# A change to a kernel

A Trainium2 kernel in raw Bass. Each change is traced through the code before it is run; then its result is given, and at the end why.

## The inputs

From the reference program:

~~~python
kernel_name = 'mk_vit_tower_cls_d4_tok_img256_r4_d806f5'
~~~

The reference program's inputs, by name, type and shape:

~~~text
x: float32 [8, 1, 1024, 64]
cls_tok: float32 [1, 1, 64]
L0_tok_d_gamma_batched: float32 [1024, 1024]
L0_tok_Wq: float32 [64, 64]
L0_tok_bq: float32 [64]
L0_tok_Wk: float32 [64, 64]
L0_tok_bk: float32 [64]
L0_tok_Wv: float32 [64, 64]
L0_tok_bv: float32 [64]
L0_tok_Wo: float32 [64, 64]
L0_tok_bo: float32 [64]
L0_tok_prelu_a: float32 []
L0_attn_Wq: float32 [64, 256]
L0_attn_Wkv: float32 [64, 512]
L0_attn_Wout: float32 [256, 64]
L0_attn_bout: float32 [64]
L0_attn_Wg: float32 [64, 256]
L0_attn_bg: float32 [256]
L0_attn_lq1: float32 [16]
L0_attn_lk1: float32 [16]
L0_attn_lq2: float32 [16]
L0_attn_lk2: float32 [16]
L0_attn_ln_gamma: float32 [32]
L0_attn_ln_beta: float32 [32]
L0_ffn_attention_mask: float32 [8, 1, 1, 1024]
L0_ffn_wr: float32 [64, 1]
L0_ffn_br: float32 [1]
L0_ffn_w1: float32 [64, 256]
L0_ffn_b1: float32 [256]
L0_ffn_w2: float32 [256, 64]
L0_ffn_b2: float32 [64]
L1_attn_Wq_comp: float32 [64, 64]
L1_attn_Wkv_comp: float32 [64, 64]
L1_attn_Wqc: float32 [64, 48]
L1_attn_Wqr: float32 [64, 16]
L1_attn_Wkc: float32 [64, 48]
L1_attn_Wkr: float32 [64, 16]
L1_attn_Wv: float32 [64, 64]
L1_ffn_weight: float32 [1, 8, 64, 64]
L1_ffn_proj_w: float32 [8, 64]
L1_ffn_proj_b: float32 [8]
L1_ffn_scale: float32 [1, 1, 64]
L2_attn_qkv_w: float32 [64, 192]
L2_attn_qkv_b: float32 [192]
L2_attn_proj_w: float32 [64, 64]
L2_attn_proj_b: float32 [64]
L2_attn_rpb_table: float32 [127, 8]
L2_ffn_Wg: float32 [64, 8]
L2_ffn_bg: float32 [8]
L2_ffn_W1: float32 [8, 64, 256]
L2_ffn_b1: float32 [8, 256]
L2_ffn_W2: float32 [8, 256, 64]
L2_ffn_b2: float32 [8, 64]
L3_attn_Wq: float32 [64, 64]
L3_attn_Wk: float32 [64, 64]
L3_attn_Wv: float32 [64, 64]
L3_ffn_ln1_w: float32 [64]
L3_ffn_ln2_w: float32 [64]
L3_ffn_wq: float32 [64, 64]
L3_ffn_wk: float32 [32, 64]
L3_ffn_wv: float32 [32, 64]
L3_ffn_wo: float32 [64, 64]
L3_ffn_router_w: float32 [8, 64]
L3_ffn_w1: float32 [8, 170, 64]
L3_ffn_w2: float32 [8, 64, 170]
L3_ffn_w3: float32 [8, 170, 64]
~~~

## The kernel

This version passes the check below. Parts that the changes do not touch are left out, as marked.

~~~python
import math
from contextlib import ExitStack, contextmanager
import concourse.bass as bass
from concourse import mybir
B, T0, D = 8, 1024, 64
T = T0 + 1
PT, NT = 114, 9
TP = PT * NT
NC, CW = 3, 342
TPB = 8
LAMBDA_INIT = 0.8 - 0.6 * math.exp(-0.3)
CAPACITY = T // 2 - 1
# ... lines 13 to 18 left out
def build(nc, A, scratch, out, stop_after=LAST):
# ... lines 20 to 27 left out
    def step(*names):
        used = pool_sems[0:len(names)]
        with nc.Block() as block:
            yield (block, *used)
        nc.all_engine_barrier(sems_to_clear=range(used[0].num, used[-1].num + 1))
    def chain(eng, sem):
        count = [0]
        def link(ins):
            count[0] += 1
            ins.then_inc(sem, 1)
            eng.wait_ge(sem, count[0])
        return link
    with stack:
        PS = stack.enter_context(nc.psum_tensor("PS", [128, 8, 512], fp32))
        ident = sb("ident", [128, 128])
# ... lines 43 to 46 left out
        mask_cols = sb("mask_cols", [PT, TP])
        mask_diag = sb("mask_diag", [PT, CW])
        earlier = sb("earlier", [PT, 2 * TP], bf16)
        select_o = sb("select_o", [128, 128], bf16)
        fold = sb("fold", [128, D])
        minus_half = sb("minus_half", [PT, NT])
        ones_row = sb("ones_row", [1, PT])
        real_row = sb("real_row", [PT, 1])
        split1 = sb("split1", [24, 1])
        split2 = sb("split2", [24, 1])
        gammaT = sb("gammaT", [128, 8, T0])
        bias_q = sb("bias_q", [PT, 2, 8, RPB])
# ... lines 59 to 65 stand in the diff
                           ("lk", 64), ("lks", 64), ("lv", 64), ("gWq", 64), ("gWk", 64), ("gWv", 64), ("fq", 64),
                           ("fqs", 64), ("fk", 32), ("fks", 32), ("fv", 32), ("fo", 64), ("router", 8)):
            W[name] = sb("w_" + name, [64, cols])
        gate_w = sb("gate_w", [65, 24])
        aWout = sb("aWout", [128, 2, 64])
        aBout = sb("aBout", [1, 64])
        lam_in = sb("lam_in", [PT, 4, 16])
        lam = sb("lam", [PT, 12])
        ln_g = sb("ln_g", [PT, 32])
        ln_b = sb("ln_b", [PT, 32])
        prelu = sb("prelu", [64, 1])
# ... lines 77 to 79 left out
        rope = sb("rope", [64, 4, TP])
        wr_b = sb("wr_b", [65, PT])
        h = sb("h", [PT, NT, D])
        xn = sb("xn", [PT, NT, D])
        sq = sb("sq", [PT, NT, D])
        stat = sb("stat", [PT, 4, 72])
        xT = sb("xT", [65, TP])
        FA = sb("FA", [128, 2, TP])
        FB = sb("FB", [128, 2, TP])
        parts = sb("parts", [128, 3, 2 * TP], bf16)
        pair_buffers = [(sb("q_pair0", [128, 2, TP], bf16), sb("k_pair0", [128, 2, TP], bf16)),
              tuple(parts[:, s, :].rearrange("p (u n) -> p u n", u=2) for s in (0, 1)),
              tuple(FB[:, s, :].bitcast(bf16).rearrange("p (u n) -> p u n", u=2) for s in (0, 1))]
        vv = sb("vv", [PT, NT, 256])
        P = sb("P", [128, 4, TP])
        att = sb("att", [PT, NT, 256])
        att_rows = att[:, :, :].rearrange("p t n -> p (t n)")
        q65, k65 = att_rows[0:65, 0:TP], att_rows[0:65, TP:2 * TP]
        gates = sb("gates", [PT, NT, 256])
        tmp = sb("tmp", [PT, NT, 256])
# ... lines 100 to 103 left out
        stat_rows = sb("stat_rows", [12, 2, PT])
        b1_cols = sb("b1_cols", [128, 18])
        b2 = sb("b2", [8, D])
        b1_rows = tmp[0:18, 0, 0:128]
        routing_rows = tmp[0:8 * NT, 0, 0:PT]
        lg = sb("lg", [PT, 5, NT, 8])
        cmp8 = tmp[:, :, 0:64].rearrange("p t (a b) -> p t a b", b=8)
        tmp_pair = tuple(tmp[:, :, :].rearrange("p t n -> p (t n)").bitcast(bf16)[:, 2 * TP * s:2 * TP * s + 2 * TP].rearrange("p (u n) -> p u n", u=2) for s in (0, 1))
        wide_tiles = [rows[0:PT, CW * n:CW * n + CW] for rows, count in (
# ... lines 113 to 124 stand in the diff
                 (W["aWv"][:, :], A["L0_attn_Wkv"][:, 256:512]),
                 (W["aWg"][0:64, :], A["L0_attn_Wg"]), (W["aWg"][64:65, :], A["L0_attn_bg"]),
                 (W["wr"][0:64, :], A["L0_ffn_wr"]), (W["wr"][64:65, :], A["L0_ffn_br"]),
                 (W["rWg"][0:64, :], A["L2_ffn_Wg"]), (W["rWg"][64:65, :], A["L2_ffn_bg"]),
                 (W["qkv"][0:64, :], A["L2_attn_qkv_w"]), (W["qkv"][64:65, :], A["L2_attn_qkv_b"]),
                 (W["wproj"][0:64, :], A["L2_attn_proj_w"]), (W["wproj"][64:65, :], A["L2_attn_proj_b"]),
                 (W["cq"][:, :], A["L1_attn_Wq_comp"]), (W["ckv"][:, :], A["L1_attn_Wkv_comp"]),
                 (W["lq"][:, 0:48], A["L1_attn_Wqc"]), (W["lq"][:, 48:64], A["L1_attn_Wqr"]),
# ... lines 133 to 151 left out
        with step("weights_loaded", "zeroed", "made") as (block, weights_loaded, zeroed, made):
            @block.sync
            def _(sp):
                for dst, src in loads:
                    sp.dma_start(dst, src).then_inc(weights_loaded, 16)
                sp.wait_ge(weights_loaded, 16 * len(loads))
            @block.gpsimd
            def _(pool):
                cleared = [(t, 0.0) for t in (wsign, ident, ident_bf, flip, mask_q, mask_k, mask_diag, mask_cols, select_o)]
# ... lines 161 to 184 left out
        with step("made", "raised", "loaded", "stored") as (block, made, raised, loaded, stored):
# ... lines 186 to 189 left out
            def _(sp):
                sp.dma_start(raw[:, 0:RPB], A["rpbT"]).then_inc(loaded, 16)
                sp.dma_start(raw[:, RPB:2 * RPB], A["rpbT_flipped"]).then_inc(loaded, 16)
                sp.wait_ge(made, 11)
                sp.dma_start(scr_t[0], table).then_inc(stored, 16)
                sp.dma_start(scr_t[1], flipped).then_inc(stored, 16)
                sp.wait_ge(stored, 32)
            @block.vector
            def _(dve):
# ... lines 199 to 204 left out
                dve.wait_ge(loaded, 32)
# ... lines 206 to 211 left out
                link(nc.vector.tensor_scalar_mul(wr_b[:, :], wr_b[:, :], W["wr"][:, :]))
# ... lines 213 to 222 left out
            def _(act):
                act.wait_ge(made, 4)
                nc.scalar.activation(lam[:, 2:4], lam[:, 0:2], ACT.Exp).then_inc(raised, 1)
        with step("loaded", "split") as (block, loaded, split):
            whole = FB[0:24, :, :].rearrange("p a n -> p (a n)")
            @block.sync
            def _(sp):
                for half in range(2):
                    for part in range(3):
                        sp.dma_start(P[8 * part:8 * part + 8, half, 0:1024], A["L1_ffn_weightT"][:, 2048 * half:2048 * half + 1024]).then_inc(loaded, 16)
                        sp.dma_start(FA[8 * part:8 * part + 8, half, 0:1024], A["L1_ffn_weightT"][:, 2048 * half + 1024:2048 * half + 2048]).then_inc(loaded, 16)
                for tile in range(2):
                    for head in range(8):
                        q0 = 227 - PT * tile
                        sp.dma_start(bias_q[:, tile, head, :], diagonal(scr_t, 1, head, q0, RPB)).then_inc(loaded, 16)
                        k0 = 1 + T - 1 - PT * (7 + tile)
                        sp.dma_start(bias_k[:, tile, head, :], diagonal(scr_t, 0, head, k0, 128)).then_inc(loaded, 16)
                sp.wait_ge(loaded, 16 * (12 + 32))
            @block.vector
            def _(dve):
                dve.wait_ge(loaded, 16 * (12 + 32))
                link = chain(dve, split)
                for q, buf in enumerate((P[0:24, 0, 0:1024], FA[0:24, 0, 0:1024], P[0:24, 1, 0:1024], FA[0:24, 1, 0:1024])):
                    dst = wsign[0:24, 1024 * q:1024 * q + 1024]
# ... lines 247 to 253 left out
        with step("loaded_even", "loaded_odd", "transposed", "copied", "b1_turned") as (block, loaded_even, loaded_odd, transposed, copied, b1_turned):
            loaded = (loaded_even, loaded_odd)
            @block.sync
            def _(sp):
                for t in range(8):
                    if t >= 2:
                        sp.wait_ge(transposed, t - 1)
                    sp.dma_start(P[:, t % 2, 0:T0], A["L0_tok_d_gamma_batched"][128 * t:128 * t + 128, :]).then_inc(loaded[t % 2], 16)
# ... lines 262 to 273 left out
            def _(act):
                act.wait_ge(b1_turned, 1)
                nc.scalar.activation(b1_cols[:, :], PS[:, 7, 0:18], ACT.Copy).then_inc(b1_turned, 1)
                for t in range(8):
                    act.wait_ge(transposed, t + 1)
                    nc.scalar.activation(gammaT[:, :, 128 * t:128 * t + 128].rearrange("p (a s) n -> p a s n", a=2),
                                         PS[:, 2 * (t % 2):2 * (t % 2) + 2, :].rearrange("p a (s n) -> p a s n", n=128),
                                         ACT.Copy).then_inc(copied, 1)
        def feature_banks(groups, terms, consume):
            def unit(g, c):
                def fill(bank):
                    pairs = terms(g, c)
                    for n, (lhsT, rhs) in enumerate(pairs):
                        last = nc.tensor.matmul(bank[0:lhsT.shape[-1], 0:CW], lhsT, rhs, start=(n == 0), stop=(n == len(pairs) - 1))
                    return last
                return fill, lambda bank: consume(g, c, bank[:, 0:CW])
            return [unit(g, c) for g in range(groups) for c in range(NC)]
        def token_banks(width, terms, consume):
            per = min(512 // width, NT)
            def unit(t0, t1):
                def fill(bank):
                    for t in range(t0, t1):
                        pairs = terms(t)
                        for n, (lhsT, rhs) in enumerate(pairs):
                            last = nc.tensor.matmul(bank[0:PT, width * (t - t0):width * (t - t0 + 1)], lhsT, rhs, start=(n == 0), stop=(n == len(pairs) - 1))
                    return last
# ... lines 300 to 303 left out
            def _(pe):
                for n, (fill, _) in enumerate(units):
                    if n >= 8:
                        pe.wait_ge(consumed, n - 7)
                    fill(PS[:, n % 8, :]).then_inc(product, 1)
# ... lines 309 to 317 left out
                    def _(pool):
                        for ap in clear:
                            nc.gpsimd.memset(ap, 0.0).then_inc(cleared, 1)
# ... lines 321 to 324 left out
        def tile(ap, t):
            return ap[:, PT * t:PT * t + PT]
# ... lines 327 to 345 left out
                def _(pool):
                    pool.wait_ge(variance, 1)
                    nc.gpsimd.tensor_tensor(stat[:, 0, 0:NT], stat[:, 3, 0:NT], minus_half[:, :], ALU.pow).then_inc(rstd, 1)
        def to_features(src, rows, dst, pad=True, scale=None):
            with step("transposed", "copied") as (block, transposed, copied):
                @block.tensor
                def _(pe):
                    for g, s in enumerate(src):
                        for t in range(NT):
                            last = nc.tensor.transpose(PS[0:rows, 3 * g + t // 3, PT * (t % 3):PT * (t % 3) + PT], s[:, t, :],
                                                       ident[0:PT, 0:PT])
                            if t % 3 == 2:
                                last.then_inc(transposed, 1)
# ... lines 359 to 375 left out
        def store_stacked(x, rows, groups, scr, splits, scale=1.0, beside=()):
            flat = x[0:rows, 0:groups, :].rearrange("p g n -> p (g n)")
# ... lines 378 to 401 left out
        def stacked_attention(nh, d, scr_q, scr_k, shared_keys, width, shared_values, causal, bias, keys_each, pair_buffers, ring_tiles, combine):
            K = 6 * d
            G = 4
            halves, padded = False, K + 3 <= 64
# ... lines 406 to 468 left out
            with step("scores_a", "taken", "scores_b", "raised", "summed", "max_ready", "turn_full", "turn_free",
# ... lines 470 to 474 left out
                def _(sp):
                    def load(g):
                        buffers = of_group(g)
                        for u in range(G):
                            (q, k), base, col = place(buffers, u)
                            h = g * G + u
                            sp.dma_start(k[base:base + K, col, :], scr_k.rearrange("h r s n -> h (r s) n")[h // 2 if shared_keys else h]).then_inc(loaded[g % 2], 16)
                            sp.dma_start(by_chunk(q)[base:base + K, :, col, :], scr_q.rearrange("h r s n -> h (r s) n")[h]).then_inc(loaded[g % 2], 16)
# ... lines 483 to 521 left out
                def _(pe):
# ... lines 523 to 563 left out
                    def weigh(m):
# ... lines 565 to 587 left out
                    for v in range(NV + 1):
# ... lines 589 to 597 left out
                        unit = (v + 1) // G
# ... lines 599 to 607 left out
                def _(act):
# ... lines 609 to 613 left out
                    copied = 0
# ... lines 615 to 626 left out
                def _(dve):
# ... lines 628 to 632 left out
                    def take_turn(n):
                        _, _, kind, s = turns[n]
# ... lines 635 to 661 left out
                def _(dve):
                    nc.vector.tensor_scalar_mul(ap, ap, real_row[:, :]).then_inc(masked, 1)
# ... lines 664 to 666 left out
                def _(pool):
                    nc.gpsimd.memset(ap, 1.0).then_inc(done, 1)
        def experts(count, hidden, func, w1, b1, w3, w2, b2_all):
            F = hidden // 2
            per = 2 if w3 is not None else 1
            SLOTS, SHARES, LAG = 3, 6, 2
# ... lines 673 to 687 left out
            with step("transposed", "copied", "stored", "weights_in", "rows_in", "doubled", "hidden_ready", "activated", "weighted",
# ... lines 689 to 713 left out
                def _(pe):
                    def accumulator(c, j):
                        return PS[64 * j:64 * j + D, 6 + c % 2, 0:CW]
                    def first(n):
                        c, e = units[n]
                        for j in range(per):
                            m = per * n + j
                            bank = 2 * (m % SLOTS)
# ... lines 722 to 730 left out
                            nc.tensor.matmul(PS[0:F, bank + 1, 0:CW], w_in[64:128, e, F * j:F * j + F], x_high, start=True, stop=True).then_inc(hidden_ready, 1)
# ... lines 732 to 748 left out
                    nc.tensor.transpose(PS[0:count * NT, 7, 0:PT], wd[:, 0:count, :].rearrange("p e t -> p (e t)"), ident[0:PT, 0:PT]).then_inc(transposed, 1)
# ... lines 750 to 752 left out
                    pe.wait_ge(copied, 1)
# ... lines 754 to 763 left out
                def _(act):
                    if w3 is None:
                        nc.scalar.activation(high, xT[0:64, :], ACT.Copy).then_inc(doubled, 1)
                    for n, (c, e) in enumerate(units):
                        for j in range(2):
                            m = per * n + (j if w3 is not None else 0)
                            bank = 2 * (m % SLOTS) + (0 if w3 is not None else j)
# ... lines 771 to 773 left out
                            if b1 is not None:
                                nc.scalar.activation(hid(n, j), PS[0:F, bank, 0:CW], func, bias=b1[:, 2 * e + j:2 * e + j + 1]).then_inc(activated, 1)
                            else:
                                nc.scalar.activation(hid(n, j), PS[0:F, bank, 0:CW], func).then_inc(activated, 1)
                @block.gpsimd
                def _(pool):
                    if w3 is not None:
                        for n, (c, e) in enumerate(units):
                            pool.wait_ge(share_in[n % SHARES], 16 * (n // SHARES + 1))
                            if n >= 3:
                                pool.wait_ge(hidden_ready, 2 * (n - 3) + 2)
                            nc.gpsimd.tensor_tensor(high[:, CW * (n % 3):CW * (n % 3) + CW], chunk(xT[0:64], c), share(n)[0:64], ALU.mult).then_inc(doubled, 1)
                @block.vector
                def _(dve):
# ... lines 788 to 790 left out
                    def add_out(c):
                        dve.wait_ge(folded_out, c + 1)
                        tiles = PS[0:PT, 6 + c % 2, 0:3 * D].rearrange("p (t n) -> p t n", n=D)
                        nc.vector.tensor_tensor(h[:, 3 * c:3 * c + 3, :], h[:, 3 * c:3 * c + 3, :], tiles, ALU.add).then_inc(added, 1)
                    dve.wait_ge(transposed, 1)
                    nc.vector.tensor_copy(wd_rows[0:count * NT, :], PS[0:count * NT, 7, 0:PT]).then_inc(copied, 1)
                    for n, (c, e) in enumerate(units):
                        if w3 is None:
                            dve.wait_ge(share_in[n % SHARES], 16 * (n // SHARES + 1))
                        for j in range(2):
                            dve.wait_ge(activated, 2 * n + j + 1)
                            other = share(n)[0:F] if w3 is None else PS[0:F, 2 * ((per * n + j) % SLOTS) + 1, 0:CW]
                            nc.vector.tensor_tensor(hid(n, j), hid(n, j), other, ALU.mult).then_inc(weighted, 1)
# ... lines 804 to 810 left out
        def route_top2(weights, K, probabilities):
# ... lines 812 to 814 left out
            with step("linked", "shift_ready", "raised") as (block, linked, shift_ready, raised):
                @block.vector
                def _(dve):
# ... lines 818 to 833 left out
                    link(nc.vector.reduce_sum(chosen, cmp8[:, :, :, :], AX.X))
                    link(nc.vector.tensor_scalar(chosen, chosen, 2.0, None, ALU.is_lt))
                    link(nc.vector.tensor_tensor(chosen, chosen, value, ALU.mult))
                    link(nc.vector.reduce_sum(stat[:, 1, 0:NT], chosen, AX.X))
                    if probabilities:
                        link(nc.vector.tensor_scalar_add(stat[:, 1, 0:NT], stat[:, 1, 0:NT], 1e-9))
                    link(nc.vector.reciprocal(stat[:, 2, 0:NT], stat[:, 1, 0:NT]))
                    link(nc.vector.tensor_tensor(wd[:, :, :].rearrange("p e t -> p t e"), chosen, bcast(stat[:, 2, 0:NT], 8), ALU.mult))
                @block.scalar
# ... lines 843 to 947 stand in the diff
        def differential_attention():
            normed()
            x64 = xT[0:64]
            v = vv[:, :, :].rearrange("p t (h n) -> p t h n", n=32)
            set_ones(v[:, :, :, 31:32])
            def project(w, dst):
                return feature_banks(2, lambda g, c: [(W[w][:, 128 * g:128 * g + 128], chunk(x64, c))], copy_chunk([dst[:, 0, :], dst[:, 1, :]], 128))
            with step("product", "consumed") as (block, product, consumed):
                through_banks(block, product, consumed, project("aWq", FA), "scalar")
            to_values = token_banks(256, lambda t: [(tile(x64, t), W["aWv"][:, :])], lambda t0, t1, tiles: nc.scalar.activation(
                v[:, t0:t1, :, 0:31], tiles.rearrange("p t (h n) -> p t h n", n=32)[:, :, :, 0:31], ACT.Copy))
            to_gates = token_banks(256, lambda t: [(tile(xT, t), W["aWg"][:, :])],
                                   lambda t0, t1, tiles: nc.scalar.activation(gates[:, t0:t1, :], tiles, ACT.Sigmoid))
            store_stacked(FA, 128, 2, scr_qa, SPLITS_Q, scale=0.25, beside=project("aWk", FB) + to_values)
            store_stacked(FB, 128, 2, scr_ka, SPLITS_K)
            mask_pad_values(vv[:, NT - 1, :])
            def combine(dve, link, g, c, O, free):
# ... lines 965 to 968 left out
                nc.vector.tensor_tensor(weighed.rearrange("p (t u n) -> p t u n", t=3, u=4)[:, :, :, 0:31], O[:, :, :, 0:31], over(rec, 31), ALU.mult).then_inc(free[0], 1)
# ... lines 970 to 974 left out
            with step("linked", "variance", "deviation", "product", "consumed") as (block, linked, variance, deviation, product, consumed):
# ... lines 976 to 978 left out
                def _(pe):
                    for n, (fill, _) in enumerate(to_gates):
                        fill(PS[:, n, :]).then_inc(product, 1)
                @block.vector
                def _(dve):
# ... lines 984 to 987 left out
                    nc.vector.tensor_scalar(stat[:, 3, :], stat[:, 2, :], 1.0 / 32, 1e-5, ALU.mult, ALU.add).then_inc(variance, 1)
# ... lines 989 to 996 left out
                def _(act):
                    for n, (_, take) in enumerate(to_gates):
                        act.wait_ge(product, n + 1)
                        take(PS[:, n, :]).then_inc(consumed, 1)
                    act.wait_ge(variance, 1)
                    nc.scalar.activation(stat[:, 2, :], stat[:, 3, :], ACT.Sqrt).then_inc(deviation, 1)
            to_features([att[:, :, 0:128], att[:, :, 128:256]], 128, [FA[:, 0, :], FA[:, 1, :]], pad=False)
            token_products(64, lambda t: [(tile(FA[:, 0], t), aWout[:, 0, :]), (tile(FA[:, 1], t), aWout[:, 1, :]), (ones_row[:, :], aBout[:, :])], add_to_h)
        def mixture_of_depths():
            normed()
            with step("product", "copied", "linked") as (block, product, copied, linked):
                wb = P[0:PT, 0, :]
                @block.tensor
                def _(pe):
                    for c in range(NC):
                        last = nc.tensor.matmul(PS[0:PT, c, 0:CW], wr_b[:, :], chunk(xT, c), start=True, stop=True)
                    last.then_inc(product, 1)
                @block.scalar
                def _(act):
                    act.wait_ge(product, 1)
                    nc.scalar.activation(wb.rearrange("p (c n) -> p c n", n=CW), PS[0:PT, 0:3, 0:CW], ACT.Copy).then_inc(copied, 1)
                @block.vector
                def _(dve):
# ... lines 1020 to 1022 left out
                    dve.wait_ge(copied, 1)
# ... lines 1024 to 1036 left out
        def rotate(dst, main, swapped, rows, table, x, scale=1.0):
# ... lines 1038 to 1043 left out
                def _(dve):
                    link = chain(dve, linked)
                    link(nc.vector.tensor_tensor(dst, dst, FB[0:rows, 1, :], ALU.add))
                    if scale != 1.0:
                        link(nc.vector.tensor_scalar_mul(dst, dst, scale))
        def latent_attention():
# ... lines 1050 to 1061 left out
            with step("transposed", "copied") as (block, transposed, copied):
                @block.tensor
                def _(pe):
                    for t in range(NT):
                        last = nc.tensor.transpose(PS[0:1, t // 3, PT * (t % 3):PT * (t % 3) + PT], negmax[:, 0, t:t + 1], ident[0:PT, 0:PT])
                    last.then_inc(transposed, 1)
                @block.vector
                def _(dve):
                    dve.wait_ge(transposed, 1)
                    nc.vector.tensor_copy(q65[64:65, :].rearrange("p (c n) -> p c n", n=CW), PS[0:1, 0:3, 0:CW]).then_inc(copied, 1)
# ... lines 1072 to 1085 left out
                def _(dve):
                    for t in range(NT):
                        b0, nb = 3 * (t % 2), t // 3 + 1
                        dve.wait_ge(scores, t + 1)
                        nc.vector.tensor_reduce(negmax[:, 0, t:t + 1], PS[0:PT, b0:b0 + nb, 0:CW], AX.XY, ALU.max, negate=True).then_inc(taken, 1)
        def wide_values_pass():
            with step("scores", "raised", "summed", "linked") as (block, scores, raised, summed, linked):
# ... lines 1093 to 1095 left out
                def _(pe):
                    def weigh(j):
                        pe.wait_ge(raised, j + 1)
                        for t in range(j, NT):
                            last = nc.tensor.matmul(O(t), tile(P[0:PT, j % 2], t), vv[:, j, 0:65], start=(j == 0 and t in (0, 5)),
                                                    stop=(j == t), skip_group_check=True)
                        last.then_inc(summed, 1)
# ... lines 1103 to 1138 left out
        def binary_experts():
# ... lines 1140 to 1144 left out
                def _(dve):
                    nc.vector.memset(gate, 0.0).then_inc(cleared, 1)
# ... lines 1147 to 1150 left out
                def _(act):
                    for half in range(2):
                        nc.scalar.activation(signs[64 * half:64 * half + 64, :], xT[0:64, :], ACT.Sign).then_inc(signed, 1)
            pairs = D // 2
            with step("mixed", "signed", "multiplied", "summed", "scaled") as (block, mixed, signed, multiplied, summed, scaled):
                SLOTS = 4
# ... lines 1157 to 1176 left out
                def _(act):
                    for n in range(len(units)):
                        act.wait_ge(mixed, n + 1)
                        if n >= SLOTS:
                            act.wait_ge(multiplied, n - SLOTS + 1)
                        nc.scalar.activation(sgb[:, CW * (n % SLOTS):CW * (n % SLOTS) + CW], PS[:, 3 + n % SLOTS, 0:CW], ACT.Sign).then_inc(signed, 1)
                @block.vector
                def _(dve):
                    for n, (o, c) in enumerate(units):
                        dve.wait_ge(signed, n + 1)
                        if n >= SLOTS:
                            dve.wait_ge(summed, n - SLOTS + 1)
                        nc.vector.tensor_tensor(prb[:, CW * (n % SLOTS):CW * (n % SLOTS) + CW], sgb[:, CW * (n % SLOTS):CW * (n % SLOTS) + CW],
                                                chunk(signs, c), ALU.mult).then_inc(multiplied, 1)
                    dve.wait_ge(summed, len(units))
                    nc.vector.tensor_scalar_mul(q65[0:64, :].rearrange("p (c n) -> p c n", n=CW), PS[0:64, 0:3, 0:CW], bscale[:, :]).then_inc(scaled, 1)
            token_products(64, lambda t: [(tile(q65[0:64], t), ident[0:64, 0:64])], add_to_h)
        def relative_attention():
# ... lines 1195 to 1203 left out
            def combine(dve, link, g, c, O, free):
# ... lines 1205 to 1207 left out
                nc.vector.tensor_tensor(heads, O[:, :, :, 0:8], over(rec, 8), ALU.mult).then_inc(free[0], 1)
# ... lines 1209 to 1215 left out
        def column_attention():
# ... lines 1217 to 1224 left out
            with step("scores", "maxed", "raised", "divided", "summed", "linked") as (block, scores, maxed, raised, divided, summed, linked):
# ... lines 1226 to 1230 left out
                def _(pe):
                    def weigh(j):
                        pe.wait_ge(divided, j + 1)
                        for t in range(NT if j == 0 else j + 1):
                            last = nc.tensor.matmul(O(t), tile(P[0:PT, j % 2], t), vv[:, j, 0:64], start=(j == 0 and t in (0, TPB)), stop=(j == NT - 1),
                                                    skip_group_check=True)
                        last.then_inc(summed, 1)
                    for j in range(NT):
# ... lines 1239 to 1248 left out
                        last.then_inc(scores, 1)
# ... lines 1250 to 1253 left out
                def _(dve):
                    link = chain(dve, linked)
                    def divide(j):
                        dve.wait_ge(raised, j + 1)
                        link(nc.vector.reciprocal(stat[:, 1, j:j + 1], stat[:, 0, j:j + 1]))
                        nc.vector.tensor_scalar_mul(vv[:, j, 0:64], vv[:, j, 0:64], stat[:, 1, j:j + 1]).then_inc(divided, 1)
                    for j in range(NT):
                        b0, nb = 3 * (j % 2), banks(j)
                        dve.wait_ge(scores, j + 1)
# ... lines 1263 to 1267 left out
                    dve.wait_ge(summed, NT)
# ... lines 1269 to 1271 left out
                def _(act):
                    for j in range(NT):
                        b0, nb = 3 * (j % 2), banks(j)
                        act.wait_ge(maxed, j + 1)
                        if j >= 2:
                            act.wait_ge(summed, j - 1)
                        nc.scalar.activation(P[0:PT, j % 2, 0:CW * nb].rearrange("p (c n) -> p c n", n=CW), PS[0:PT, b0:b0 + nb, 0:CW], ACT.Exp,
                                             bias=negmax[:, 1, j:j + 1], scale=0.125, accum_out=stat[:, 0, j:j + 1]).then_inc(raised, 1)
        def grouped_block():
# ... lines 1281 to 1292 left out
            def combine(dve, link, g, c, O, free):
# ... lines 1294 to 1296 left out
                nc.vector.tensor_tensor(heads, O[:, :, :, 0:16], over(rec, 16), ALU.mult).then_inc(free[0], 1)
            stacked_attention(4, 16, scr_qc, scr_kc, True, 17, True, True, False, 2, pair_buffers[0:2], wide_tiles, combine)
            to_features([sq], 64, [xT[0:64, :]], pad=False)
            token_products(64, lambda t: [(tile(x64, t), W["fo"][:, :])],
                           lambda t0, t1, tiles: nc.vector.tensor_tensor(xn[:, t0:t1, :], xn[:, t0:t1, :], tiles, ALU.add))
            with step("added") as (block, added):
                @block.vector
                def _(dve):
                    nc.vector.tensor_tensor(h[:, :, :], h[:, :, :], xn[:, :, :], ALU.add).then_inc(added, 1)
            normalise(xn[:, :, :], tmp[:, :, 0:64], False, 1e-6)
            to_features([tmp[:, :, 0:64]], 64, [xT[0:64, :]], scale=rms2[:, :])
            route_top2(W["router"][:, :], 64, True)
# ... lines 1309 to 1316 stand in the diff
                @block.sync
                def _(sp):
                    full = NT - 1
                    sp.dma_start(out[:, 0:full * PT, :].rearrange("b (t p) d -> b p t d", p=PT)[b], h[:, 0:full, :]).then_inc(stored, 16)
                    sp.dma_start(out[:, full * PT:T, :][b], h[0:T - full * PT, full, :]).then_inc(stored, 16)
                    sp.wait_ge(stored, 32)
def diagonal(scr, which, head, first, width):
    base = scr[which, head]
    return bass.AP(base.tensor, base.offset + first - (PT - 1), [[1, PT], [1, width]])
def _layout(inputs):
# ... lines 1327 to 1353 left out
    half = lambda n: np.arange(n) ^ 8
# ... lines 1355 to 1378 left out
    arrays, A = {}, {}
    for name, a in _layout(inputs).items():
        arrays["in_" + name] = a
        A[name] = nc.dram_tensor("in_" + name, a.shape, _mybir.dt.from_np(a.dtype), kind="ExternalInput").ap()
# ... lines 1383 to 1392 left out
~~~

## The check

Each version is built for the chip and then run in the instruction-level simulator with its race detector on. The run must end, and the outputs must be finite and agree with the reference within bounds. A version can fail by a data race, a semaphore race, a deadlock, NaN or inf, wrong values, a read of memory that it has not written, or a refusal by the build. The simulator fills memory that was never written with NaN and refuses most reads of bytes that still belong to an earlier tile. The race detector takes semaphore waits and drains, with what follows from them, as order. Queue order serves between TensorE's matmuls and transposes, except in the row-tile case below; on another engine it does not order a compute instruction's write after an earlier compute instruction's read, whatever the distance. It also counts as data races, when nothing orders them, two engines on one PSUM bank and 32-partition quadrant, reads included; two matmuls from different row tiles of one tiling mode into one bank and quadrant; and two Pool instructions in which different Q7 cores both read or both write the same 16 partitions, the cores being counted from each operand's start partition. A wait on an engine's compute instruction covers its earlier compute instructions. Most reads of SBUF or PSUM bytes last written under another tensor's name are refused, padding included.

## Change 1, to the kernel above

~~~diff
--- before.py
+++ after.py
@@ -59,7 +59,7 @@
         bias_k = sb("bias_k", [PT, 2, 8, 128])
         wsign = sb("wsign", [128, 64 * 64], bf16)
         W = {}
-        for name, cols in (("tWq", 64), ("tWk", 64), ("tWv", 64), ("tWo", 64), ("aWg", 256), ("wr", 1), ("rWg", 8),
+        for name, cols in (("tWq", 128), ("tWk", 128), ("tWv", 64), ("tWo", 64), ("aWg", 256), ("wr", 1), ("rWg", 8),
                            ("qkv", 192), ("wproj", 64)):
             W[name] = sb("w_" + name, [65, cols])
         for name, cols in (("aWq", 256), ("aWk", 256), ("aWv", 256), ("cq", 64), ("ckv", 64), ("lq", 64), ("lqs", 64),
@@ -113,12 +113,12 @@
             (P[:, :, :].rearrange("p a n -> p (a n)"), 12), (gates[:, :, :].rearrange("p t n -> p (t n)"), 6),
             (tmp[:, :, :].rearrange("p t n -> p (t n)"), 6)) for n in range(count)]
         q114, k114 = att_rows[:, 0:TP], att_rows[:, TP:2 * TP]
-        x_tok = FB[:, 0, 0:8 * D].rearrange("p (t d) -> p t d", d=D)
         scr_qa, scr_ka, scr_qb, scr_kb, scr_qc, scr_kc, scr_t, scr_w = scratch
         def bcast(ap, n):
             return ap.unsqueeze(2).to_broadcast([ap.shape[0], ap.shape[1], n])
-        loads = [(W["tWq"][0:64, :], A["L0_tok_Wq"]), (W["tWq"][64:65, :], A["L0_tok_bq"]),
-                 (W["tWk"][0:64, :], A["L0_tok_Wk"]), (W["tWk"][64:65, :], A["L0_tok_bk"]),
+        loads = [(W["t" + n][0:64, half:half + 64], A["L0_tok_" + n]) for n in ("Wq", "Wk") for half in (0, 64)]
+        loads += [(W["tW" + n][64:65, half:half + 64], A["L0_tok_b" + n]) for n in "qk" for half in (0, 64)]
+        loads += [
                  (W["tWv"][0:64, :], A["L0_tok_Wv"]), (W["tWv"][64:65, :], A["L0_tok_bv"]),
                  (W["tWo"][0:64, :], A["L0_tok_Wo"]), (W["tWo"][64:65, :], A["L0_tok_bo"]),
                  (W["aWq"][:, :], A["L0_attn_Wq"]), (W["aWk"][:, :], A["L0_attn_Wkv"][:, 0:256]),
@@ -843,105 +843,206 @@
                 def _(act):
                     act.wait_ge(shift_ready, 1)
                     nc.scalar.activation(raised_, shifted, ACT.Exp).then_inc(raised, 1)
-        def tokeniser(b):
-            hT = FB[0:64, 1, :]
-            q, k, ret = FA[0:64, 0, 0:T0], FA[0:64, 1, 0:T0], q65
-            v = vv[:, :, 0:64]
-            vt = x_tok
-            with step("loaded", "transposed", "copied", "padded") as (block, loaded, transposed, copied, padded):
+        def tokenise():
+            flat = parts[:, :, :].rearrange("p a n -> p (a n)").bitcast(fp32)
+            x_in = [flat[:, 512 * e:512 * e + 512].rearrange("p (t d) -> p t d", d=D) for e in range(2)]
+            vt = [flat[:, 1024 + 512 * e:1536 + 512 * e].rearrange("p (t d) -> p t d", d=D) for e in range(2)]
+            xs = [xT[:, 0:T0], att_rows[0:65, 0:T0]]
+            qk2 = [(FA[:, 0, 0:T0], FA[:, 1, 0:T0]), (FB[:, 0, 0:T0], FB[:, 1, 0:T0])]
+            rets = [t[:, :, :].rearrange("p u n -> p (u n)").bitcast(fp32)[0:65, 0:T0] for t in pair_buffers[0]]
+            tmp_rows = tmp[:, :, :].rearrange("p t n -> p (t n)")
+            hTs = [tmp_rows[0:64, TP * e:TP * e + TP] for e in range(2)]
+            below = gates[:, :, :].rearrange("p t n -> p (t n)")[0:64, 0:512]
+            h_out = [h, xn]
+            X, Q, K, V, WO, H = range(6)
+            ON_ACT = (X, Q, K, H)
+            small = []
+            def slot(b, s):
+                ahead, behind = b + 1 < B, b >= 1
+                if s == 1 and ahead:
+                    return [(X, b + 1, 0), (X, b + 1, 1)]
+                if s == 2 and behind:
+                    return [(WO, b - 1, 0), (WO, b - 1, 1)]
+                if s == 3 and ahead:
+                    return [(Q, b + 1, 0), (Q, b + 1, 1)]
+                if s == 4 and behind:
+                    return [(H, b - 1, 0), (H, b - 1, 1)]
+                if s == 5 and ahead:
+                    return [(K, b + 1, 0), (K, b + 1, 1)]
+                if s == 6 and ahead:
+                    return [(V, b + 1, 0)]
+                return []
+            small += [(X, 0, 0), (X, 0, 1), (Q, 0, 0), (Q, 0, 1), (K, 0, 0), (K, 0, 1), (V, 0, 0)]
+            n_front = len(small)
+            for b in range(B):
+                for s in range(8):
+                    small += slot(b, s)
+            small += [(WO, B - 1, 0), (WO, B - 1, 1), (H, B - 1, 0), (H, B - 1, 1)]
+            by_act = [u for u in small if u[0] in ON_ACT]
+            by_dve = [u for u in small if u[0] not in ON_ACT]
+            with step("made", "x_even", "x_odd", "cls_in", "scores", "decayed", "summed", "ret_out", "filled", "act_took", "dve_took", "linked",
+                      "stored_even", "stored_odd") as (
+                    block, made, x_even, x_odd, cls_in, scores, decayed, summed, ret_out, filled, act_took, dve_took, linked, stored_even, stored_odd):
+                loaded, stored = (x_even, x_odd), (stored_even, stored_odd)
+                def wait_taken(eng, unit):
+                    if unit[0] in ON_ACT:
+                        eng.wait_ge(act_took, by_act.index(unit) + 1)
+                    else:
+                        eng.wait_ge(dve_took, by_dve.index(unit) + 1)
                 @block.sync
                 def _(sp):
-                    sp.dma_start(x_tok[:, :, :], A["x"].rearrange("b o (t p) d -> b (o p) t d", p=128)[b]).then_inc(loaded, 16)
-                    sp.dma_start(hT[:, 0:1], A["cls_tok"]).then_inc(loaded, 16)
+                    def load(b):
+                        sp.dma_start(x_in[b % 2], A["x"].rearrange("b o (t p) d -> b (o p) t d", p=128)[b]).then_inc(loaded[b % 2], 16)
+                    for e in range(2):
+                        sp.dma_start(hTs[e][:, 0:1], A["cls_tok"]).then_inc(cls_in, 16)
+                    load(0)
+                    load(1)
+                    for b in range(B):
+                        if b + 2 < B:
+                            wait_taken(sp, (X, b, 1))
+                            load(b + 2)
+                        wait_taken(sp, (H, b, 1))
+                        full = NT - 1
+                        sp.dma_start(out[b, 0:full * PT, :].rearrange("(t p) d -> p t d", p=PT), h_out[b % 2][:, 0:full, :]).then_inc(stored[b % 2], 16)
+                        sp.dma_start(out[b, full * PT:T, :], h_out[b % 2][0:T - full * PT, full, :]).then_inc(stored[b % 2], 16)
+                    for e in range(2):
+                        sp.wait_ge(stored[e], 32 * B // 2)
+                @block.gpsimd
+                def _(pool):
+                    for e in range(2):
+                        nc.gpsimd.memset(hTs[e][:, T:TP], 0.0).then_inc(made, 1)
+                        nc.gpsimd.memset(rets[e][64:65, :], 1.0).then_inc(made, 1)
+                    nc.gpsimd.memset(xs[1][64:65, :], 1.0).then_inc(made, 1)
                 @block.tensor
                 def _(pe):
-                    pe.wait_ge(loaded, 32)
-                    for t in range(8):
-                        last = nc.tensor.transpose(PS[0:64, t // 4, 128 * (t % 4):128 * (t % 4) + 128], x_tok[:, t, :], ident[:, :])
-                    last.then_inc(transposed, 1)
+                    def fill(n):
+                        kind, b, half = small[n]
+                        if n >= 3:
+                            wait_taken(pe, small[n - 3])
+                        bank = PS[:, 5 + n % 3, :]
+                        e, cols = b % 2, slice(512 * half, 512 * half + 512)
+                        if kind == X:
+                            if half == 0:
+                                pe.wait_ge(loaded[e], 16 * (b // 2 + 1))
+                            for t in range(4):
+                                last = nc.tensor.transpose(bank[0:64, 128 * t:128 * t + 128], x_in[e][:, 4 * half + t, :], ident[:, :])
+                        elif kind in (Q, K):
+                            wait_taken(pe, (X, b, half))
+                            last = nc.tensor.matmul(bank, W[("tWq", "tWk")[kind == K]][:, :], xs[e][:, cols], start=True, stop=True)
+                        elif kind == V:
+                            for t in range(8):
+                                last = nc.tensor.matmul(bank[:, D * t:D * t + D], xs[e][:, 128 * t:128 * t + 128], W["tWv"][:, :], start=True, stop=True)
+                        elif kind == WO:
+                            pe.wait_ge(ret_out, 2 * b + half + 1)
+                            last = nc.tensor.matmul(bank[0:64, :], W["tWo"][:, :], rets[e][:, cols], start=True, stop=True)
+                        else:
+                            wait_taken(pe, (WO, b, 1))
+                            for t in (range(TPB) if half == 0 else range(TPB, NT)):
+                                last = nc.tensor.transpose(bank[0:PT, D * (t % TPB):D * (t % TPB) + D], tile(hTs[e], t), ident[0:64, 0:64])
+                        last.then_inc(filled, 1)
+                    def weigh(m):
+                        b, s = m // 8, m % 8
+                        pe.wait_ge(decayed, m + 1)
+                        if s == 0:
+                            pe.wait_ge(dve_took, by_dve.index((V, b, 0)) + 1)
+                            if b:
+                                pe.wait_ge(ret_out, 2 * b)
+                        for c in range(2):
+                            last = nc.tensor.matmul(PS[64 * c:64 * c + 64, 4, :], vt[b % 2][:, s, :], P[:, m % 4, 512 * c:512 * c + 512], start=(s == 0), stop=(s == 7))
+                        last.then_inc(summed, 1)
+                    pe.wait_ge(made, 5)
+                    for n in range(n_front):
+                        fill(n)
+                    n = n_front
+                    for m in range(8 * B):
+                        b, s = m // 8, m % 8
+                        if s == 0:
+                            wait_taken(pe, (K, b, 1))
+                        if m >= 2:
+                            pe.wait_ge(decayed, m - 1)
+                        q, k = qk2[b % 2]
+                        for c in range(2):
+                            last = nc.tensor.matmul(PS[:, 2 * (m % 2) + c, :], k[64 * c:64 * c + 64, 128 * s:128 * s + 128],
+                                                    q[64 * c:64 * c + 64, 512 * c:512 * c + 512], start=True, stop=True)
+                        last.then_inc(scores, 1)
+                        if m:
+                            weigh(m - 1)
+                        for _ in slot(b, s):
+                            fill(n)
+                            n += 1
+                    weigh(8 * B - 1)
+                    for n in range(n, len(small)):
+                        fill(n)
                 @block.scalar
                 def _(act):
-                    act.wait_ge(transposed, 1)
-                    nc.scalar.activation(xT[0:64, 0:T0].rearrange("p (a n) -> p a n", a=2), PS[0:64, 0:2, :], ACT.Copy).then_inc(copied, 1)
-                @block.gpsimd
-                def _(pool):
-                    nc.gpsimd.memset(hT[:, T:TP], 0.0).then_inc(padded, 1)
-                    pool.wait_ge(padded, 1)
-                    nc.gpsimd.memset(q65[64:65, :], 1.0).then_inc(padded, 1)
-                    nc.gpsimd.memset(FA[64:128, :, 0:T0], 0.0).then_inc(padded, 1)
-            with step("product", "copied") as (block, product, copied):
-                @block.tensor
-                def _(pe):
-                    for n, w in enumerate((W["tWq"], W["tWk"])):
+                    def take(n):
+                        kind, b, half = small[n]
+                        if kind not in ON_ACT:
+                            return
+                        bank, e, cols = PS[:, 5 + n % 3, :], b % 2, slice(512 * half, 512 * half + 512)
+                        act.wait_ge(filled, n + 1)
+                        if kind == X:
+                            nc.scalar.activation(xs[e][0:64, cols], bank[0:64, :], ACT.Copy).then_inc(act_took, 1)
+                        elif kind in (Q, K):
+                            if b >= 2 and half == 0:
+                                act.wait_ge(scores, 8 * (b - 1))
+                            nc.scalar.activation(qk2[e][kind == K][:, cols], bank, ACT.Copy).then_inc(act_took, 1)
+                        else:
+                            if b >= 2 and half == 0:
+                                act.wait_ge(stored[e], 32 * (b // 2))
+                            t0, t1 = (0, TPB) if half == 0 else (TPB, NT)
+                            nc.scalar.activation(h_out[e][:, t0:t1, :], bank[0:PT, 0:D * (t1 - t0)].rearrange("p (t d) -> p t d", d=D), ACT.Copy).then_inc(act_took, 1)
+                    def take_sums(b):
+                        act.wait_ge(summed, 8 * b + 8)
+                        if b >= 2:
+                            act.wait_ge(dve_took, by_dve.index((WO, b - 2, 1)) + 1)
                         for c in range(2):
-                            nc.tensor.matmul(PS[0:64, 2 * n + c, :], w[:, :], xT[:, 512 * c:512 * c + 512], start=True, stop=True).then_inc(product, 1)
-                    for t in range(8):
-                        last = nc.tensor.matmul(PS[:, 4, D * t:D * t + D], xT[:, 128 * t:128 * t + 128], W["tWv"][:, :], start=True, stop=True)
-                    last.then_inc(product, 1)
-                @block.scalar
-                def _(act):
-                    for n, dst in enumerate((q, k)):
-                        act.wait_ge(product, 2 * n + 2)
-                        nc.scalar.activation(dst.rearrange("p (a n) -> p a n", a=2), PS[0:64, 2 * n:2 * n + 2, :], ACT.Copy).then_inc(copied, 1)
-                @block.vector
-                def _(dve):
-                    dve.wait_ge(product, 5)
-                    nc.vector.tensor_copy(vt[:, :, :], PS[:, 4, :].rearrange("p (t d) -> p t d", d=D)).then_inc(copied, 1)
-            with step("scores", "decayed", "summed", "copied") as (block, scores, decayed, summed, copied):
-                @block.tensor
-                def _(pe):
-                    def weigh(s):
-                        pe.wait_ge(decayed, s + 1)
-                        for c in range(2):
-                            last = nc.tensor.matmul(PS[64 * c:64 * c + 64, 6 + c, :], vt[:, s, :], P[:, s % 2, 512 * c:512 * c + 512], start=(s == 0), stop=(s == 7))
-                        last.then_inc(summed, 1)
-                    for s in range(8):
-                        if s >= 2:
-                            pe.wait_ge(decayed, s - 1)
-                        for c in range(2):
-                            last = nc.tensor.matmul(PS[:, 2 * (s % 2) + c, :], FA[:, 1, 128 * s:128 * s + 128], FA[:, 0, 512 * c:512 * c + 512], start=True, stop=True)
-                        last.then_inc(scores, 1)
-                        if s:
-                            weigh(s - 1)
-                    weigh(7)
-                @block.vector
-                def _(dve):
-                    for s in range(8):
-                        dve.wait_ge(scores, s + 1)
-                        if s >= 2:
-                            dve.wait_ge(summed, s - 1)
-                        nc.vector.tensor_tensor(P[:, s % 2, 0:T0].rearrange("p (a n) -> p a n", a=2), gammaT[:, s, :].rearrange("p (a n) -> p a n", a=2),
-                                                PS[:, 2 * (s % 2):2 * (s % 2) + 2, :], ALU.mult).then_inc(decayed, 1)
-                @block.scalar
-                def _(act):
-                    act.wait_ge(summed, 8)
-                    for c in range(2):
-                        nc.scalar.activation(ret[0:64, 512 * c:512 * c + 512], PS[64 * c:64 * c + 64, 6 + c, :], ACT.Copy).then_inc(copied, 1)
-            with step("product", "linked") as (block, product, linked):
-                @block.tensor
-                def _(pe):
-                    for c in range(2):
-                        last = nc.tensor.matmul(PS[0:64, c, :], W["tWo"][:, :], ret[:, 512 * c:512 * c + 512], start=True, stop=True)
-                    last.then_inc(product, 1)
+                            nc.scalar.activation(rets[b % 2][0:64, 512 * c:512 * c + 512], PS[64 * c:64 * c + 64, 4, :], ACT.Copy).then_inc(ret_out, 1)
+                    act.wait_ge(made, 5)
+                    for n in range(n_front):
+                        take(n)
+                    n = n_front
+                    for m in range(8 * B):
+                        b, s = m // 8, m % 8
+                        if s == 1 and b:
+                            take_sums(b - 1)
+                        for _ in slot(b, s):
+                            take(n)
+                            n += 1
+                    take_sums(B - 1)
+                    for n in range(n, len(small)):
+                        take(n)
                 @block.vector
                 def _(dve):
                     link = chain(dve, linked)
-                    y = PS[0:64, 0:2, :]
-                    below = FA[0:64, 0, 0:T0].rearrange("p (a n) -> p a n", a=2)
-                    dve.wait_ge(product, 1)
-                    link(nc.vector.tensor_scalar(below, y, 0.0, prelu[:, :], ALU.min, ALU.mult))
-                    link(nc.vector.scalar_tensor_tensor(hT[:, 1:T].rearrange("p (a n) -> p a n", a=2), y, 0.0, below, ALU.max, ALU.add))
-            with step("transposed", "copied") as (block, transposed, copied):
-                @block.tensor
-                def _(pe):
-                    for t in range(NT):
-                        last = nc.tensor.transpose(PS[0:PT, t // TPB, D * (t % TPB):D * (t % TPB) + D], tile(hT, t), ident[0:64, 0:64])
-                    last.then_inc(transposed, 1)
-                @block.vector
-                def _(dve):
-                    dve.wait_ge(transposed, 1)
-                    nc.vector.tensor_copy(h[:, 0:TPB, :], PS[0:PT, 0, :].rearrange("p (t d) -> p t d", d=D)).then_inc(copied, 1)
-                    nc.vector.tensor_copy(h[:, TPB:NT, :], PS[0:PT, 1:2, 0:D]).then_inc(copied, 1)
+                    def take(n):
+                        kind, b, half = small[n]
+                        if kind in ON_ACT:
+                            return
+                        bank, e = PS[:, 5 + n % 3, :], b % 2
+                        dve.wait_ge(filled, n + 1)
+                        if kind == V:
+                            nc.vector.tensor_copy(vt[e], bank.rearrange("p (t d) -> p t d", d=D)).then_inc(dve_took, 1)
+                        else:
+                            link(nc.vector.tensor_scalar(below, bank[0:64, :], 0.0, prelu[:, :], ALU.min, ALU.mult))
+                            nc.vector.scalar_tensor_tensor(hTs[e][:, 1 + 512 * half:513 + 512 * half], bank[0:64, :], 0.0, below, ALU.max, ALU.add).then_inc(dve_took, 1)
+                    dve.wait_ge(cls_in, 32)
+                    dve.wait_ge(made, 5)
+                    for n in range(n_front):
+                        take(n)
+                    n = n_front
+                    for m in range(8 * B):
+                        b, s = m // 8, m % 8
+                        dve.wait_ge(scores, m + 1)
+                        if m >= 4:
+                            dve.wait_ge(summed, m - 3)
+                        nc.vector.tensor_tensor(P[:, m % 4, 0:T0].rearrange("p (a n) -> p a n", a=2), gammaT[:, s, :].rearrange("p (a n) -> p a n", a=2),
+                                                PS[:, 2 * (m % 2):2 * (m % 2) + 2, :], ALU.mult).then_inc(decayed, 1)
+                        for _ in slot(b, s):
+                            take(n)
+                            n += 1
+                    for n in range(n, len(small)):
+                        take(n)
         def normed(eps=1e-5):
             normalise(h[:, :, :], xn[:, :, :], True, eps)
             to_features([xn], 64, [xT[0:64, :]])
@@ -1309,8 +1410,19 @@
             experts(8, 170, ACT.Silu, A["L3_ffn_w1T"], None, A["L3_ffn_w3T"], A["L3_ffn_w2T"], None)
         layers = [differential_attention, mixture_of_depths, latent_attention, binary_experts, relative_attention, erf_experts,
                   column_attention, grouped_block]
+        tokenise()
         with nc.Fori(0, B) as b:
-            tokeniser(b)
+            with step("cleared", "loaded") as (block, cleared, loaded):
+                full = NT - 1
+                @block.gpsimd
+                def _(pool):
+                    nc.gpsimd.memset(h[:, full, :], 0.0).then_inc(cleared, 1)
+                @block.sync
+                def _(sp):
+                    sp.dma_start(h[:, 0:full, :], out[:, 0:full * PT, :].rearrange("b (t p) d -> b p t d", p=PT)[b]).then_inc(loaded, 16)
+                    sp.wait_ge(cleared, 1)
+                    sp.dma_start(h[0:T - full * PT, full, :], out[:, full * PT:T, :][b]).then_inc(loaded, 16)
+                    sp.wait_ge(loaded, 32)
             for layer in layers[0:stop_after - 1]:
                 layer()
             with step("stored") as (block, stored):
~~~

### Trace

1. Hunk by hunk.
 - W tiles: `tWq` and `tWk` grow from 64 to 128 columns, 512 more bytes per partition in all.
 - `x_tok` is removed. `loads` fills both 64-column halves of `tWq` and `tWk`.
 - `tokeniser(b)` is replaced by one `tokenise()` for all 8 batches, with 14 semaphores. PSUM banks 0-3 hold scores, bank 4 sums, banks 5-7 small units. Buffers are slices of `parts`, `xT`, `att`, `FA`, `FB`, `q_pair0`, `k_pair0`, `tmp`, `gates`, `h`, `xn` and `P`.
 - The `Fori` body now clears the last tile of `h` and loads `h` back from `out`.

2. Weights and names. The first comprehension gives `A["L0_tok_Wq"]` and `A["L0_tok_Wk"]` to columns 0:64 and 64:128. The second gives `bq` and `bk` to row 64 of both halves. All 65x128 elements are written, and the wait is `16 * len(loads)`. Growth is small. The size of `pool_sems` stands in left-out lines, so the 14-name step cannot be checked there.

3. Views. `parts` as fp32 holds 3*2052/2 = 3078 columns; `x_in` and `vt` use 0:2048. `tmp_rows` has 2304 columns and `hTs` uses 2052. `rets` are 1026 fp32 columns cut to 1024. `gates` supplies 512 columns on 64 partitions. All fit, and bitcasts keep the tensor's name.

4. Pool memsets. `hTs` covers partitions 0-63 with cores 0-3. `rets[e][64:65]` and `xs[1][64:65]` start at partition 64 and use core 0 only. No two cores share a 16-partition group, and every reader sits behind `made` 5. Row 64 of `xT` for `xs[0]` was set before; the old matmul read it too.

5. Loads of x. Is a semaphore shared by two loads in flight? `load(b + 2)` follows `wait_taken(sp, (X, b, 1))`, and X(b) was filled after `pe.wait_ge(loaded[e], 16 * (b // 2 + 1))`. So b=0 lands at 16 before b=2 starts, and b=1 uses the other semaphore.

6. Scores and P. At m=0 and 1 banks 0,1 and 2,3 are filled; at m=2 PE waits `decayed` 1, which is batch m=0 consumed. Row tile c always writes bank 2*(m%2)+c, so the two row tiles never share a bank. P: DVE at m=4 waits `summed` 1, so weigh(0) has read slot 0. At m=63 it waits 60, that is weigh(59), the last user of slot 3.

7. Bank 4. weigh(8b) waits `ret_out` 2b, so ACT has read both halves of the previous sums. The two `start=(s == 0)` matmuls lie in partitions 0-63 and 64-127; the Trainium skill's PSUM page clears bits by bank and quadrant, so neither group clears the other's.

8. Small banks. Fill n uses bank 5+n%3 after `wait_taken(pe, small[n - 3])`. Unit n=3 (Q,0,1) waits for X(0,0). No bank is overwritten before its reader has finished.

9. Buffer reuse across batches.
 - `xs[e]`: X(b) is taken after its fill, which is later in PE order than V(b-2).
 - `qk2`: Q(2) waits `scores` 8, the whole of batch 0.
 - `vt`: V(2) is filled at m=14, after weigh(7) at m=8.
 - `rets`: sums of b wait for WO(b-2,1) taken.
 - `hTs`: WO(b) is filled after H(b-2).
 - `h_out`: H(2) waits `stored` 32, both stores of batch 0.
 The column `hTs[:, 0:1]` comes from `cls_in`, waited by DVE before its first WO, which PE then waits for.

10. Could the engines lock? Batch 1 by hand: at m=8 PE issues scores and weigh(7); ACT at s=1 runs `take_sums(0)` on `summed` 8; PE at m=9 runs weigh(8) on `ret_out` 2, then fills X(2). ACT takes X after the sums. WO(0) at m=10 needs `ret_out` 1 and 2, already given. H(0) at m=12 needs WO taken at m=10. The store of batch 0 precedes load(3), needed at m=17. No cycle shows. The tail at m=63 runs the same order.

11. `below`. DVE's `take` for a WO unit issues `link(nc.vector.tensor_scalar(below, ...))` and then `scalar_tensor_tensor(..., below, ALU.max, ALU.add).then_inc(dve_took, 1)`. The write-to-read edge is closed by `link`'s wait. Is the next write to `below` ordered after this read? There is one `below` buffer for both halves and all batches.
 - At m=10 the slot is `[(WO, 0, 0), (WO, 0, 1)]`. DVE takes half 0, ending with the `scalar_tensor_tensor` that reads `below`; only `dve_took` is raised, and DVE never waits on `dve_took`.
 - Half 1 begins with `dve.wait_ge(filled, n + 1)`, then `tensor_scalar` writes `below`.
 - Does `filled` for half 1 imply half 0 was taken? Before small index n, PE waits for small[n-3]. The neighbours in `small` are X(2,0), X(2,1), WO(0,0), WO(0,1), so n-3 is X(2,0), taken by ACT. The other wait is `ret_out` 2, from ACT. Neither follows from DVE's half-0 read.
 - `linked` is raised only by each `tensor_scalar`; the wait on it comes after the write and covers instructions up to the write, too late to order that write behind the read.
 So the half-1 write of `gates[0:64, 0:512]` is unordered against the half-0 read on the same engine. The check's statement that queue order off TensorE does not order a compute instruction's write after an earlier compute instruction's read, at any distance, applies directly. The Trainium skill's VectorE page likewise says that its DRAIN is not a data-visibility fence.

12. Does a different path save it for other batches? Between WO(b,1) and WO(b+1,0) the later units wait for H, which waits for WO taken, so that pair is ordered. The pair inside one batch is not; at the end, the tail WO(7,0), WO(7,1) repeats it, with n-3 a unit before the tail.

13. The `Fori` body. The memset of `h[:, full, :]` is followed by `sp.wait_ge(cleared, 1)` before the DMA on the same bytes; the other DMA touches tiles 0 to 7. `stored` of tokenise was waited to 32*4 = 128 on both semaphores. No fault.

14. Forecast. The one firm fault is the unordered reuse of `below` within each pair of WO units, met first at m=10 and present on every schedule because no wait exists to order it. Values, deadlock and bounds show nothing. The open points are the unseen semaphore pool and whether a one-time fill of `q_pair0` is disturbed; neither is visible. A data race is the expected failure.

Verdict before the run: it fails with a data race (chance of passing: 7 in 100).

### Result

The version failed with a data race.

~~~text
RaceCondition: Single-core race (core 0)
WRITE(gates) without proper synchronization with prior op READ(gates) which is DVE instruction #64, but this WRITE is only synchronized with DVE instructions through #63.
Prior Instruction I-1672 : DVE TensorScalarPtr wait:S[step_11]>=1 out=[dt.float32@tmp_set+1:[[2304, 64], [1, 512]]] in=[dt.float32@PS_set+3072:[[4096, 64], [1, 512]], 0, dt.float32@gates_set:[[2304, 64], [1, 512]]] op0=AluOpType.max reverse0=False op1=AluOpType.add reverse1=False apply_transpose=False is_tensor_scalar_addr=False is_scalar_tensor_tensor=True is_tensor_tensor_scan=False negate_second_output=False  update:S[step_10]++1
Current Instruction I-1674 : DVE TensorScalarPtr wait:S[step_8]>=18 out=[dt.float32@gates_set:[[2304, 64], [1, 512]]] in=[dt.float32@PS_set+3584:[[4096, 64], [1, 512]], 0, dt.float32@prelu_set:[[1, 64], [1, 1]]] op0=AluOpType.min reverse0=False op1=AluOpType.mult reverse1=False apply_transpose=False is_tensor_scalar_addr=False is_scalar_tensor_tensor=False is_tensor_tensor_scan=False negate_second_output=False  update:S[step_11]++1
~~~

## Trying a fix

Step 11 found this fault: I-1672 is the half-0 `scalar_tensor_tensor` reading `below` in `gates`, DVE #64; I-1674 is half 1's `tensor_scalar`, whose `S[step_8]>=18` is `filled` 18. A repair must make DVE wait for `dve_took` of its earlier units before writing `below`.

~~~diff
--- before.py
+++ after.py
@@ -1025,4 +1025,5 @@
                             nc.vector.tensor_copy(vt[e], bank.rearrange("p (t d) -> p t d", d=D)).then_inc(dve_took, 1)
                         else:
+                            dve.wait_ge(dve_took, by_dve.index(small[n]))
                             link(nc.vector.tensor_scalar(below, bank[0:64, :], 0.0, prelu[:, :], ALU.min, ALU.mult))
                             nc.vector.scalar_tensor_tensor(hTs[e][:, 1 + 512 * half:513 + 512 * half], bank[0:64, :], 0.0, below, ALU.max, ALU.add).then_inc(dve_took, 1)
~~~

`by_dve` begins V(0), V(1), WO(0,0), WO(0,1), so the waits of the first pair are 2 and 3; the 3 counts the `scalar_tensor_tensor` that read `below`. Every counted unit precedes the wait on DVE, so no deadlock arises, and later increments follow the wait. No semaphore or space is added. The risk is a later fault that this race hid, in the rest of `tokenise` or in left-out lines that use `q_pair0` and `k_pair0`. Chance of passing: 80 in 100.

The patched version passed the check.

The run confirms that the printed edit passes the check, though the patched version was not run on a chip. It is a cure: the shared write now waits for the earlier read, in the tail pair too. "A repair must make DVE wait for `dve_took`" is too strong: any wait or drain that covers that read before the write, or scratch bytes not shared, would do. The wait ahead of half 0 adds nothing that `below` needs, since step 12 shows the pair across batches already ordered.

## Why change 1 failed

The rule is the check's: queue order off TensorE does not order a compute instruction's write after an earlier compute instruction's read, whatever the distance. The old tokeniser wrote `below` once per step, and `nc.all_engine_barrier` ended the step.

Chip harm is unclear: the Trainium skill's VectorE page reports stale same-engine reads after writes, which is the opposite order from a write after a read.

The trace in hindsight. The forecast was right, and step 11 decided it. Its support from the DRAIN warning is thin, since that warning concerns a read after a write. Step 2 left the size of `pool_sems` open because its lines are left out, and step 14 left `q_pair0` open; the patched version keeps both, so the check accepts them. Step 12's repeat in the tail, WO(7,0) and WO(7,1), was not reported on its own; it runs through the same patched lines.

To carry over. When steps separated by barriers are merged into a pipeline, check each scratch buffer that units on one engine other than TensorE reuse: the next write needs a semaphore wait or a drain that covers the earlier reads of those bytes, directly or through another engine, not just the wait linking write to read.
